# A change to a kernel

A Trainium2 kernel in Tile for eight cores. Each change is traced through the code before it is run; then its result is given, and at the end why.

## The inputs

From the reference program:

~~~python
kernel_name = 'mk_adj_preln_d2_adj_r2_608ef7'
_drawn_inputs = setup_float32
def setup_float32(seed: int=0):
    np.random.seed(seed)
    _w = jnp.asarray
    def _rec_inputs():
        import jax
        import jax.numpy as jnp
        _gk = jax.random.key(0)
        x = -0.0002928 + 1 * jax.random.normal(jax.random.fold_in(_gk, 1), (4096, 256), jnp.float32)
        _a = jax.random.bernoulli(jax.random.fold_in(_gk, 2), 0.000976562, (4096, 4096))
        _a = jnp.logical_or(_a, jnp.swapaxes(_a, -1, -2))
        _a = jnp.logical_or(_a, jnp.eye(4096, dtype=bool))
        _af = _a.astype(jnp.float32)
        adj = _af
        return (x, adj)
    x, adj = _rec_inputs()
    def _L0_gnn_setup():
        import jax, jax.numpy as jnp
        import numpy as np
        N = 4096
        D = 256
        L = 2
        NEG_SLOPE = 0.01
        def _gat_layer(x, W, adj):
            proj = x @ W
            Wh, Ws = jnp.split(proj, 2, axis=-1)
            scores = Wh @ Ws.T
            a = jax.nn.softmax(scores, axis=-1) * adj
            out = a @ Wh
            out = out + x
            return jax.nn.leaky_relu(out, NEG_SLOPE)
        key = jax.random.key(0)
        k1, k2, k3 = jax.random.split(key, 3)
        inputs = jax.random.normal(k1, (N, D), dtype=jnp.float32)
        adj = jax.random.randint(k2, (N, N), 0, 2).astype(jnp.float32)
        W_stack = jax.random.normal(k3, (L, D, 2 * D), dtype=jnp.float32) * (1.0 / np.sqrt(D))
        return {'inputs': inputs, 'adj': adj, 'W_stack': W_stack}
    _L0_gnn_all = _L0_gnn_setup()
    _L0_gnn_in = {k: v for k, v in _L0_gnn_all.items() if k in ('W_stack',)}
    del _L0_gnn_all
    def _L1_gnn_setup():
        import jax, jax.numpy as jnp
        import numpy as np
        N = 4096
        IN_C = 256
        OUT_C = 256
        key = jax.random.key(0)
        k1, k2, k3 = jax.random.split(key, 3)
        adj_matrix = jax.random.uniform(k1, (N, N), dtype=jnp.float32)
        x = jax.random.uniform(k2, (N, IN_C), dtype=jnp.float32)
        weight = jax.random.uniform(k3, (IN_C, OUT_C), dtype=jnp.float32) / 4 - 0.125
        return {'x': x, 'adj_matrix': adj_matrix, 'weight': weight}
    _L1_gnn_all = _L1_gnn_setup()
    _L1_gnn_in = {k: v for k, v in _L1_gnn_all.items() if k in ('weight',)}
    del _L1_gnn_all
    return {'x': x, 'adj': adj, 'L0_gnn_W_stack': _L0_gnn_in['W_stack'], 'L1_gnn_weight': _L1_gnn_in['weight']}
def setup_float32(seed=0):
    import zlib
    import numpy as np
    out = dict(_drawn_inputs(seed))
    spreads = {}
    factors = {'L0_gnn_W_stack': 3.848}
    for name, (base, spread) in spreads.items():
        noise = np.random.default_rng([zlib.crc32(name.encode()), seed]).standard_normal(out[name].shape)
        drawn = base * np.exp(spread * noise) if base else spread * noise
        out[name] = jnp.asarray(drawn.astype(out[name].dtype))
    for name, factor in factors.items():
        out[name] = (out[name] * factor).astype(out[name].dtype)
    return out
def setup_inputs():
    return {k: jnp.asarray(v).astype(jnp.bfloat16) for k, v in setup_float32(0).items()}
~~~

## The kernel

This version passes the check below.

~~~python
from contextlib import ExitStack
import concourse.bass as bass
import concourse.tile as tile
from concourse import mybir
BF = mybir.dt.bfloat16
HF = mybir.dt.float16
F32 = mybir.dt.float32
AF = mybir.ActivationFunctionType
ALU = mybir.AluOpType
AX = mybir.AxisListType
ET = mybir.EngineType
N, D, R, T = 4096, 256, 8, 4
P = 128
EPS = 1e-5
SLOPE = 0.01
def input_shard_spec():
    rows = (("core_a", "core_b", "hbm"), None)
    return {"x": rows, "adj": rows}
def kernel(tc, ins, outs):
    nc = tc.nc
    out = outs[0]
    with ExitStack() as es_:
        pool = lambda name, bufs: es_.enter_context(tc.sbuf_pool(name=name, bufs=bufs))
        pspool = lambda name, bufs: es_.enter_context(tc.psum_pool(name=name, bufs=bufs))
        const, keep, work, ework = pool("const", 1), pool("keep", 1), pool("work", 2), pool("ework", 3)
        adjp, small, snd_p, hTp = pool("adjp", 4), pool("small", 3), pool("snd_p", 4), pool("hTp", 4)
        ps_s, ps_t, ps_o = pspool("ps_s", 4), pspool("ps_t", 2), pspool("ps_o", 2)
        kv = [[keep.tile([P, R, 512], HF, name=f"kv{l}_{c}") for c in range(T)] for l in range(2)]
        gg = [keep.tile([P, R, D], HF, name=f"gg{c}") for c in range(T)]
        og = [kv[0][c][:, 0:4, :].rearrange("p a (b f) -> p (a b) f", b=2).bitcast(BF) for c in range(T)]
        cc = es_.enter_context(tc.collective(
            replica_groups=[list(range(R))], shared_outs=[a[:] for a in (*kv[0], *kv[1], *gg)], sems=16,
        ))
        es_.enter_context(tc.manual_schedule(engines={ET.PE, ET.DVE, ET.Activation, ET.Pool, ET.SP}))
        nc.scalar.preload_act_table_set("natural_log_exp_and_others")
        x0 = keep.tile([P, T, D], BF, name="x0")
        nc.sync.dma_start(out=x0[:], in_=ins["x"].rearrange("(t p) d -> p t d", p=P))
        wst = [const.tile([P, 2, 512], BF, name=f"wst{l}") for l in range(2)]
        wv = ins["L0_gnn_W_stack"].rearrange("l (k p) e -> l p k e", p=P)
        nc.sync.dma_start(out=wst[0][:], in_=wv[0])
        adj = [None] * T
        def load_adj(t):
            adj[t] = adjp.tile([P, N], BF, name="adj")
            (nc.sync if t == 0 else nc.gpsimd).dma_start(out=adj[t][:], in_=ins["adj"][t * P:(t + 1) * P, :])
        load_adj(0)
        zw = const.tile([P, 512], BF, name="zw")
        nc.vector.memset(zw[:], 0.0)
        ident = const.tile([P, P], BF, name="ident")
        nc.gpsimd.memset(ident[:], 0.0)
        nc.gpsimd.affine_select(
            out=ident[:], in_=ident[:], compare_op=ALU.not_equal, fill=1.0, base=0,
            pattern=[[-1, P]], channel_multiplier=1,
        )
        identh = const.tile([P, P], HF, name="identh")
        nc.vector.tensor_copy(identh[:], ident[:])
        eps_t = const.tile([P, 1], F32, name="eps_t")
        nc.vector.memset(eps_t[:], EPS)
        warm = ps_o.tile([P, 512], F32, name="o")
        for _ in range(9):
            nc.tensor.matmul(warm[:], zw[:, 0:P], zw[:], start=True, stop=True)
        at = [[keep.tile([P, R, P], BF, name=f"at{t}_{c}") for c in range(T)] for t in range(T)]
        resid = [[keep.tile([P, D], HF, name=f"res{l}_{t}") for t in range(T)] for l in range(2)]
        xr = [keep.tile([P, D], F32, name=f"xr{t}") for t in range(T)]
        qt = [[keep.tile([P, 2, P], HF, name=f"qt{l}_{t}") for t in range(T)] for l in range(2)]
        yown = [keep.tile([P, D], HF, name=f"yown{t}") for t in range(T)]
        dinv = keep.tile([P, T], F32, name="dinv")
        ldinv = keep.tile([P, T], F32, name="ldinv")
        deg = keep.tile([P, T], F32, name="deg")
        degh = keep.tile([P, T, 4], F32, name="degh")
        def bcast(dst, src, sem):
            dst = dst if isinstance(dst, bass.AP) else dst[:]
            inc = cc.remote_dma_broadcast_einops(dst, src[:], remote_sem=cc.sems[sem], repeat="R p f -> S p R f")
            cc.wait_inc(cc.sems[sem], inc, acquire=[dst])
        def proj_a(l, t, early=False):
            tp = ps_s.tile([P, 2, P], HF, name="s") if early else ps_o.tile([P, 2, P], HF, name="o")
            for k in range(2):
                nc.tensor.transpose(tp[:, k, :], resid[l][t][:, k * P:(k + 1) * P], identh[:])
            hT = hTp.tile([P, 2, P], HF, name="hT")
            if early:
                nc.vector.tensor_copy(hT[:], tp[:])
            else:
                nc.scalar.activation(out=hT[:], in_=tp[:], func=AF.Copy)
            return hT
        def proj_b(l, t, hT):
            pj = ps_o.tile([P, 512], F32, name="o")
            for k in range(2):
                nc.tensor.matmul(pj[:, 0:D], hT[:, k, :], wst[l][:, k, 0:D], start=k == 0, stop=k == 1)
            for m in range(2):
                for k in range(2):
                    nc.tensor.matmul(
                        pj[:, D + m * P:D + (m + 1) * P], wst[l][:, k, D + m * P:D + (m + 1) * P], hT[:, k, :],
                        start=k == 0, stop=k == 1,
                    )
            snd = snd_p.tile([P, 512], HF, name="snd")
            nc.scalar.activation(out=snd[:], in_=pj[:], func=AF.Copy)
            bcast(kv[l][t], snd, l * T + t)
            return snd
        def proj_c(l, t, snd):
            tq = ps_o.tile([P, 2, P], HF, name="o")
            for k in range(2):
                nc.tensor.transpose(tq[:, k, :], snd[:, k * P:(k + 1) * P], identh[:])
            nc.scalar.activation(out=qt[l][t][:], in_=tq[:], func=AF.Copy)
        def adj_tr(t, c, dve=False):
            tp = ps_t.tile([P, R, P], BF, name="tp")
            for r in range(R):
                o = r * 512 + c * P
                nc.tensor.transpose(tp[:, r, :], adj[t][:, o:o + P], ident[:])
            if dve:
                nc.vector.tensor_copy(at[t][c][:], tp[:])
            else:
                nc.scalar.activation(out=at[t][c][:], in_=tp[:], func=AF.Copy)
        mv = small.tile([P, T, 2], F32, name="mv0")
        lv = small.tile([P, T], F32, name="lv0")
        sc = small.tile([P, T], F32, name="sc0")
        cent = [work.tile([P, D], F32, name="f32p" if t % 2 else "f32w") for t in range(T)]
        def ln_bn(t):
            bst = small.tile([P, 6], F32, name="ln_st")
            nc.vector.bn_stats(out=bst[:], in_=x0[:, t, :])
            nc.vector.bn_aggr(out=mv[:, t, :], in_=bst[:])
        def ln_rstd(a, b):
            nc.scalar.activation(out=lv[:, a:b], in_=mv[:, a:b, 1], func=AF.Ln, bias=eps_t[:])
            nc.scalar.activation(out=sc[:, a:b], in_=lv[:, a:b], func=AF.Exp, scale=-0.5)
        def ln_cent(t):
            nc.vector.tensor_scalar(
                out=cent[t][:], in0=x0[:, t, :], scalar1=mv[:, t, 0:1], scalar2=0.0, op0=ALU.subtract, op1=ALU.max
            )
        def ln_mul(t):
            nc.vector.tensor_scalar(out=resid[0][t][:], in0=cent[t][:], scalar1=sc[:, t:t + 1], scalar2=None, op0=ALU.mult)
        ln_bn(0)
        ln_rstd(0, 1)
        ln_cent(0)
        ln_bn(1)
        ln_mul(0)
        hT0 = proj_a(0, 0, True)
        ln_bn(2)
        ln_bn(3)
        ln_rstd(1, T)
        snds = [proj_b(0, 0, hT0)]
        load_adj(1)
        for t in range(1, T):
            ln_cent(t)
        for t in range(1, T):
            ln_mul(t)
        hTs = [proj_a(0, t, True) for t in range(1, T)]
        proj_c(0, 0, snds[0])
        snds += [proj_b(0, t, hTs[t - 1]) for t in range(1, T)]
        nc.gpsimd.dma_start(out=wst[1][:], in_=wv[1])
        load_adj(2)
        wg = const.tile([P, 2, D], BF, name="wg")
        nc.gpsimd.dma_start(out=wg[:], in_=ins["L1_gnn_weight"].rearrange("(k p) e -> p k e", p=P))
        load_adj(3)
        adj_tr(0, 0)
        adj_tr(0, 1, True)
        da = [keep.tile([P, D], F32, name=f"da{t}") for t in range(1, T)]
        def degree_dve(t, h):
            junk = const.tile([P, 1024], BF, name="djunk")
            nc.vector.tensor_scalar(
                out=junk[:], in0=adj[t][:, h * 1024:(h + 1) * 1024], scalar1=1.0, scalar2=0.0,
                op0=ALU.mult, op1=ALU.add, accum_out=degh[:, t, h:h + 1],
            )
        def degree_ops(t):
            a = da[t - 1]
            yield lambda: nc.gpsimd.tensor_tensor(out=a[:], in0=adj[t][:, 0:D], in1=adj[t][:, D:2 * D], op=ALU.add)
            for b in range(2, N // D):
                yield lambda b=b: nc.gpsimd.tensor_tensor(out=a[:], in0=a[:], in1=adj[t][:, b * D:(b + 1) * D], op=ALU.add)
        st = {}
        def s_stage(l, t, c):
            s = [ps_s.tile([P, 512], F32, name="s") for _ in range(2)]
            if (l, t) not in st:
                st[l, t] = dict(nm=small.tile([P, T], F32, name="nm"), ls=small.tile([P, 2 * T], F32, name="ls"), obs=[], n=0)
            d = st[l, t]
            i = d["n"]
            d["n"] += 1
            nm = d["nm"]
            hm = small.tile([P, 2], F32, name="hm")
            for h in range(2):
                for k in range(2):
                    nc.tensor.matmul(
                        s[h][:], qt[l][t][:, k, :],
                        kv[l][c][:, h * 4:(h + 1) * 4, D + k * P:D + (k + 1) * P], start=k == 0, stop=k == 1,
                    )
                nc.vector.reduce_max(hm[:, h:h + 1], s[h][:], axis=AX.X, negate=True)
            nc.vector.tensor_tensor(out=nm[:, i:i + 1], in0=hm[:, 0:1], in1=hm[:, 1:2], op=ALU.min)
            e = [ework.tile([P, 512], HF, name=f"e{h}") for h in range(2)]
            for h in range(2):
                nc.scalar.activation(
                    out=e[h][:], in_=s[h][:], func=AF.Exp, bias=nm[:, i:i + 1], accum_out=d["ls"][:, h * T + i:h * T + i + 1]
                )
            return e
        def t_stage(l, t, c, e):
            tp = ps_t.tile([P, R, P], HF, name="tp")
            for r in range(R):
                nc.tensor.transpose(tp[:, r, :], e[r // 4][:, (r % 4) * P:(r % 4 + 1) * P], identh[:])
            pt = ework.tile([P, R, P], HF, name="pt")
            nc.vector.tensor_tensor(out=pt[:], in0=tp[:], in1=at[t][c][:], op=ALU.mult)
            return pt
        def o_stage(l, t, c, pt):
            o = ps_o.tile([P, D], F32, name="o")
            for r in range(R):
                nc.tensor.matmul(o[:], pt[:, r, :], kv[l][c][:, r, 0:D], start=r == 0, stop=r == R - 1)
            obs = st[l, t]["obs"]
            if len(obs) < T - 1:
                ob = work.tile([P, D], F32, name=f"ob{len(obs)}")
                nc.scalar.activation(out=ob[:], in_=o[:], func=AF.Copy)
                obs.append(ob)
                return None
            return o
        def weights_a(l, t):
            d = st[l, t]
            d["nmin"] = small.tile([P, 1], F32, name="nmin")
            nc.vector.tensor_reduce(out=d["nmin"][:], in_=d["nm"][:], axis=AX.X, op=ALU.min)
            d["w"] = small.tile([P, 2, T], F32, name="w")
            for h in range(2):
                nc.scalar.activation(out=d["w"][:, h, :], in_=d["nm"][:], func=AF.Exp, scale=-1.0, bias=d["nmin"][:])
        def weights_b(l, t):
            d = st[l, t]
            junk = small.tile([P, 2 * T], F32, name="junk")
            lt = small.tile([P, 1], F32, name="lt")
            nc.vector.scalar_tensor_tensor(
                out=junk[:], in0=d["w"][:].rearrange("p h c -> p (h c)"), scalar=1.0, in1=d["ls"][:],
                op0=ALU.mult, op1=ALU.mult, accum_out=lt[:],
            )
            rl = small.tile([P, 1], F32, name="rl")
            nc.vector.reciprocal(rl[:], lt[:])
            wl = small.tile([P, T], F32, name="wl")
            nc.vector.tensor_scalar(out=wl[:], in0=d["w"][:, 0, :], scalar1=rl[:], scalar2=None, op0=ALU.mult)
            d["wl"] = wl
            d["acc"] = resid[l][t]
        def partial(l, t, i):
            d = st[l, t]
            na = hTp.tile([P, D], F32, name="acc")
            if (l, t) == (1, T - 1):
                nc.vector.scalar_tensor_tensor(
                    out=na[:], in0=d["obs"][i][:], scalar=d["wl"][:, i:i + 1], in1=d["acc"][:], op0=ALU.mult, op1=ALU.add
                )
            else:
                ob = d["obs"][i]
                nc.gpsimd.tensor_scalar(
                    out=ob[:], in0=ob[:], scalar1=d["wl"][:, i:i + 1], scalar2=0.0, op0=ALU.mult, op1=ALU.add
                )
                nc.gpsimd.tensor_tensor(out=na[:], in0=ob[:], in1=d["acc"][:], op=ALU.add)
            d["acc"] = na
        def finish(l, t, o):
            d = st[l, t]
            pre = work.tile([P, D], F32, name="f32p")
            nc.vector.scalar_tensor_tensor(
                out=pre[:], in0=o[:], scalar=d["wl"][:, T - 1:T], in1=d["acc"][:], op0=ALU.mult, op1=ALU.add
            )
            if l == 0:
                nc.vector.scalar_tensor_tensor(out=resid[1][t][:], in0=pre[:], scalar=SLOPE, in1=pre[:], op0=ALU.mult, op1=ALU.max)
                return
            xo = work.tile([P, D], F32, name="f32w")
            if t == T - 1:
                nc.vector.scalar_tensor_tensor(out=xo[:], in0=pre[:], scalar=SLOPE, in1=pre[:], op0=ALU.mult, op1=ALU.max)
                nc.vector.tensor_tensor(out=xr[t][:], in0=xo[:], in1=x0[:, t, :], op=ALU.add)
            else:
                nc.scalar.activation(out=xo[:], in_=pre[:], func=AF.Relu, scale=1.0 - SLOPE)
                nc.gpsimd.tensor_scalar(out=pre[:], in0=pre[:], scalar1=SLOPE, scalar2=0.0, op0=ALU.mult, op1=ALU.add)
                nc.gpsimd.tensor_tensor(out=pre[:], in0=pre[:], in1=x0[:, t, :], op=ALU.add)
                nc.gpsimd.tensor_tensor(out=xr[t][:], in0=xo[:], in1=pre[:], op=ALU.add)
        def finish_f(t):
            d = st[1, t]
            bst = small.tile([P, 6], F32, name="ln_st")
            nc.vector.bn_stats(out=bst[:], in_=xr[t][:])
            mv = small.tile([P, 2], F32, name="g_mv")
            nc.vector.bn_aggr(out=mv[:], in_=bst[:])
            lv = small.tile([P, 1], F32, name="g_lv")
            nc.scalar.activation(out=lv[:], in_=mv[:, 1:2], func=AF.Ln, bias=eps_t[:])
            sc = small.tile([P, 1], F32, name="g_sc")
            nc.scalar.activation(out=sc[:], in_=lv[:], func=AF.Exp, scale=-0.5, bias=ldinv[:, t:t + 1])
            d["g"] = (mv, sc)
        def finish_g(t):
            mv, sc = st[1, t]["g"]
            nb = small.tile([P, 1], F32, name="g_nb")
            nc.vector.scalar_tensor_tensor(out=nb[:], in0=mv[:, 0:1], scalar=-1.0, in1=sc[:], op0=ALU.mult, op1=ALU.mult)
            g = work.tile([P, D], HF, name="g")
            nc.scalar.activation(out=g[:], in_=xr[t][:], func=AF.Relu, scale=sc[:], bias=nb[:])
            return g
        def y_a(t, g):
            tp = ps_o.tile([P, 2, P], HF, name="o")
            for k in range(2):
                nc.tensor.transpose(tp[:, k, :], g[:, k * P:(k + 1) * P], identh[:])
            gT = hTp.tile([P, 2, P], HF, name="hT")
            nc.scalar.activation(out=gT[:], in_=tp[:], func=AF.Copy)
            return gT
        def y_b(t, gT):
            py = ps_o.tile([P, D], F32, name="o")
            for k in range(2):
                nc.tensor.matmul(py[:], gT[:, k, :], wg[:, k, :], start=k == 0, stop=k == 1)
            nc.scalar.activation(out=yown[t][:], in_=py[:], func=AF.Copy)
            bcast(gg[t], yown[t], 8 + t)
        order = ((0, 0), (1, 0), (0, 1), (1, 1), (0, 2), (1, 2), (0, 3), (2, 0), (1, 3), (2, 1), (2, 2), (2, 3))
        items = [(l, *a) for l in range(2) for a in (*order, *((3, c) for c in range(T)))]
        last_of = {(l, t): max(n for n, i in enumerate(items) if i[:2] == (l, t)) for l in range(2) for t in range(T)}
        zt = [None] * T
        def z_own(t):
            zt[t] = ps_s.tile([P, D], F32, name="s")
            nc.tensor.matmul(zt[t][:], identh[:], yown[t][:], start=True, stop=False)
        def z_part(t, c):
            for r in range(R):
                nc.tensor.matmul(
                    zt[t][:], at[t][c][:, r, :], gg[c][:, r, :], start=False, stop=c == T - 1 and r == R - 1
                )
        def z_fin(t):
            rl = work.tile([P, D], F32, name="f32w")
            nc.scalar.activation(out=rl[:], in_=zt[t][:], func=AF.Relu, scale=dinv[:, t:t + 1])
            fo = work.tile([P, D], BF, name="fo")
            nc.vector.tensor_tensor(out=fo[:], in0=rl[:], in1=xr[t][:], op=ALU.add)
            bcast(og[t], fo, 12 + t)
            nc.sync.dma_start(out=out.rearrange("(r t p) d -> t p r d", r=R, t=T)[t], in_=og[t])
        dq = [op for t in range(1, T) for op in degree_ops(t)]
        aq = [(t, c) for t in range(2, T) for c in range(T)]
        NI = len(items)
        es, pts = {}, {}
        stages = []
        degree_dve(0, 0)
        degree_dve(0, 1)
        es[0] = s_stage(*items[0])
        adj_tr(0, 2)
        proj_c(0, 1, snds[1])
        for n in range(NI + 2):
            prev = n - 2
            lt_prev = items[prev][:2] if prev >= 0 and last_of[items[prev][:2]] == prev else None
            lt_mid = items[n - 1][:2] if 1 <= n <= NI and last_of[items[n - 1][:2]] == n - 1 else None
            lt_cur = items[n][:2] if n < NI and last_of[items[n][:2]] == n else None
            if lt_cur:
                weights_a(*lt_cur)
            if n == 1:
                pts[n] = t_stage(*items[n], es.pop(n))
            if n + 1 < NI:
                es[n + 1] = s_stage(*items[n + 1])
            ready, stages = stages, []
            for kind, t_, arg in ready:
                if kind == "a":
                    stages.append(("b", t_, proj_a(1, t_)))
                elif kind == "b":
                    stages.append(("c", t_, proj_b(1, t_, arg)))
                elif kind == "c":
                    proj_c(1, t_, arg)
                elif kind == "f":
                    stages.append(("g", t_, finish_f(t_)))
                elif kind == "g":
                    stages.append(("ya", t_, finish_g(t_)))
                elif kind == "ya":
                    stages.append(("yb", t_, y_a(t_, arg)))
                else:
                    y_b(t_, arg)
            if lt_cur:
                weights_b(*lt_cur)
                partial(*lt_cur, 0)
            if lt_mid:
                partial(*lt_mid, 1)
            if prev >= 0:
                o = o_stage(*items[prev], pts.pop(prev))
                if o is not None:
                    partial(*lt_prev, 2)
                    finish(*lt_prev, o)
                    stages.append(("af"[lt_prev[0]], lt_prev[1], None))
            if n < NI and n != 1:
                pts[n] = t_stage(*items[n], es.pop(n))
            if n == 0:
                adj_tr(0, 3, True)
                adj_tr(1, 0)
                proj_c(0, 2, snds[2])
                proj_c(0, 3, snds[3])
                degree_dve(0, 2)
                degree_dve(0, 3)
            if n in (1, 2, 3):
                adj_tr(1, n)
            if n >= 5 and aq:
                adj_tr(*aq.pop(0))
            for _ in range(3):
                if dq and n >= 3:
                    dq.pop(0)()
            if n == 21:
                nc.vector.reduce_sum(deg[:, 0:1], degh[:, 0, :], axis=AX.X)
                for t in range(1, T):
                    nc.vector.reduce_sum(deg[:, t:t + 1], da[t - 1][:], axis=AX.X)
                d1 = small.tile([P, T], F32, name="d1")
                nc.scalar.activation(out=d1[:], in_=deg[:], func=AF.Ln, bias=1.0)
                nc.scalar.activation(out=dinv[:], in_=d1[:], func=AF.Exp, scale=-0.5)
                nc.vector.tensor_scalar(out=ldinv[:], in0=d1[:], scalar1=-0.5, scalar2=None, op0=ALU.mult)
        finish_f(T - 1)
        g3 = finish_g(T - 1)
        z_own(0)
        z_own(1)
        for c in range(2):
            z_part(0, c)
        gT3 = y_a(T - 1, g3)
        z_part(1, 0)
        y_b(T - 1, gT3)
        z_part(1, 1)
        for t in range(2):
            z_part(t, 2)
        z_own(2)
        z_own(3)
        for c in range(3):
            z_part(2, c)
        for t in range(3):
            z_part(t, 3)
            z_fin(t)
        for c in range(4):
            z_part(3, c)
        z_fin(3)
~~~

## The check

Each version is built for the chip and then run in the instruction-level simulator with its race detector on. The run must end, and the outputs must be finite and agree with the reference within bounds. A version can fail by a data race, a semaphore race, a deadlock, NaN or inf, wrong values, a read of memory that it has not written, or a refusal by the build. The simulator fills memory that was never written with NaN and refuses most reads of bytes that still belong to an earlier tile. Tile gives a tile its slot at its first write; tiles of one tag take their slots in the order in which the code first writes them, while other ready work may be reordered; a deadlock over slots is found when the kernel is built.

## Change 1, to the kernel above

~~~diff
--- before.py
+++ after.py
@@ -151,18 +151,17 @@
         load_adj(3)
         adj_tr(0, 0)
         adj_tr(0, 1, True)
-        da = [keep.tile([P, D], F32, name=f"da{t}") for t in range(1, T)]
+        djunk = const.tile([P, 1024], BF, name="djunk")
+        djunk2 = const.tile([P, 1024], BF, name="djunk2")
         def degree_dve(t, h):
-            junk = const.tile([P, 1024], BF, name="djunk")
             nc.vector.tensor_scalar(
-                out=junk[:], in0=adj[t][:, h * 1024:(h + 1) * 1024], scalar1=1.0, scalar2=0.0,
+                out=djunk[:], in0=adj[t][:, h * 1024:(h + 1) * 1024], scalar1=1.0, scalar2=0.0,
                 op0=ALU.mult, op1=ALU.add, accum_out=degh[:, t, h:h + 1],
             )
-        def degree_ops(t):
-            a = da[t - 1]
-            yield lambda: nc.gpsimd.tensor_tensor(out=a[:], in0=adj[t][:, 0:D], in1=adj[t][:, D:2 * D], op=ALU.add)
-            for b in range(2, N // D):
-                yield lambda b=b: nc.gpsimd.tensor_tensor(out=a[:], in0=a[:], in1=adj[t][:, b * D:(b + 1) * D], op=ALU.add)
+        def degree_act(t, h):
+            nc.scalar.activation(
+                out=djunk2[:], in_=adj[t][:, h * 1024:(h + 1) * 1024], func=AF.Copy, accum_out=degh[:, t, h:h + 1]
+            )
         st = {}
         def s_stage(l, t, c):
             s = [ps_s.tile([P, 512], F32, name="s") for _ in range(2)]
@@ -308,7 +307,7 @@
             nc.vector.tensor_tensor(out=fo[:], in0=rl[:], in1=xr[t][:], op=ALU.add)
             bcast(og[t], fo, 12 + t)
             nc.sync.dma_start(out=out.rearrange("(r t p) d -> t p r d", r=R, t=T)[t], in_=og[t])
-        dq = [op for t in range(1, T) for op in degree_ops(t)]
+        dq = [(t, h) for t in range(1, T) for h in range(4)]
         aq = [(t, c) for t in range(2, T) for c in range(T)]
         NI = len(items)
         es, pts = {}, {}
@@ -348,12 +347,12 @@
             if lt_cur:
                 weights_b(*lt_cur)
                 partial(*lt_cur, 0)
-            if lt_mid:
-                partial(*lt_mid, 1)
             if prev >= 0:
                 o = o_stage(*items[prev], pts.pop(prev))
+                if lt_mid:
+                    partial(*lt_mid, 1)
+                    partial(*lt_mid, 2)
                 if o is not None:
-                    partial(*lt_prev, 2)
                     finish(*lt_prev, o)
                     stages.append(("af"[lt_prev[0]], lt_prev[1], None))
             if n < NI and n != 1:
@@ -369,13 +368,10 @@
                 adj_tr(1, n)
             if n >= 5 and aq:
                 adj_tr(*aq.pop(0))
-            for _ in range(3):
-                if dq and n >= 3:
-                    dq.pop(0)()
-            if n == 21:
-                nc.vector.reduce_sum(deg[:, 0:1], degh[:, 0, :], axis=AX.X)
-                for t in range(1, T):
-                    nc.vector.reduce_sum(deg[:, t:t + 1], da[t - 1][:], axis=AX.X)
+            if dq and n >= 13:
+                degree_act(*dq.pop(0))
+            if n == 25:
+                nc.vector.reduce_sum(deg[:], degh[:], axis=AX.X)
                 d1 = small.tile([P, T], F32, name="d1")
                 nc.scalar.activation(out=d1[:], in_=deg[:], func=AF.Ln, bias=1.0)
                 nc.scalar.activation(out=dinv[:], in_=d1[:], func=AF.Exp, scale=-0.5)
~~~

### Trace

1. The diff, hunk by hunk.
 - Hunk 1 drops the three `da` tiles ([P, 256] F32), makes `djunk` one tile instead of one per call, and adds `djunk2` ([P, 1024] BF). `degree_ops` (Pool adds) becomes `degree_act`, an ACT Copy with `accum_out=degh[:, t, h:h + 1]`.
 - Hunk 2 makes `dq` a list of 12 (t, h) pairs.
 - Hunk 3 moves `partial(*lt_mid, 1)` behind `o_stage` and moves partial 2 from `lt_prev` to `lt_mid`.
 - Hunk 4 runs one `degree_act` per trip from n = 13, moves the block that forms `deg`, `d1`, `dinv` and `ldinv` from n = 21 to n = 25, and uses one reduce over all of `degh`.

2. Space and scratch. Per partition, 3 × 1024 bytes of `da` leave and 2048 bytes of `djunk2` arrive, so the footprint shrinks. `djunk` is written only by DVE, `djunk2` only by ACT, and nothing reads either. Repeated writes to each stay on one queue under Tile's tracked dependencies, so neither buffer creates an unordered pair.

3. Is the new ACT operation legal? Its input is `adj[t][:, h * 1024:(h + 1) * 1024]`, SBUF bf16. Its output is [P, 1024] bf16 in SBUF and its accumulator is one F32 column. The Trainium skill's page on activation tables states that the accumulator output adds the fp32 results along the free dimension and works with bf16 or fp32 and SBUF operands. The adjacency values are 0 and 1, so the sum is exact. For h = 3 the slice ends at 4096 = N, in bounds. All four `adj` tiles have their own slot (`adjp` has 4), so tile t is still present at trips 13 to 24.

4. Does every `degh` element get written before the reduce? Row 0 comes from `degree_dve(0, 0)` and `(0, 1)` before the loop and `(0, 2)`, `(0, 3)` at n = 0. Rows 1 to 3 need 12 ACT operations. Trip 13 takes (1, 0), trip 18 takes (2, 1), and trip 24 takes (3, 3). At n = 25 `dq` is empty and `nc.vector.reduce_sum(deg[:], degh[:], axis=AX.X)` turns [P, 4, 4] into [P, 4]. The producer count closes: 4 + 12 = 16.

5. Does partial 2 find its `obs[2]`? In layer 0 the item indices are t0: 0, 2, 4, 6; t1: 1, 3, 5, 8; t2: 7, 9, 10, 11; t3: 12 to 15. `lt_mid` is t0 at n = 7, where `o_stage` has run through item 5, so `obs` holds items 0, 2 and 4. For t2 at n = 12, `o_stage(items[10])` has just appended the third. For t3 at n = 16, item 14 has just been appended. In layer 1 the last case is n = 32 = NI, `lt_mid` = (1, 3), prev = 30; the guard `1 <= n <= NI` admits it and item 30 supplies `obs[2]`. `d["wl"]` was formed one trip earlier by `weights_b`. The index order holds in both layers.

6. Can the moved partials block a slot? Tag `acc` has 4 slots. For t0, partial 0 is at n = 6, partials 1 and 2 at n = 7, and `finish` at n = 8. For t1, partial 0 is at n = 8, taking the fourth slot, and partial 1 at n = 9 reuses the first, whose reader was t0's partial 1. Tag `ob1` has 2 slots, first written at n = 4 and 5 for t0 and t1; t2 needs one at n = 11, after t0's partial 1 at n = 7. `ob2` is consumed earlier than before. Lasts 6, 8, 11 and 15 are never adjacent, so `lt_mid` and `lt_prev` never coincide. No wait cycle follows from this hunk.

7. The moved block writes `ldinv` and `dinv`. Who reads them first? `dinv` is read by `z_fin`, after the loop, which is safe. `ldinv` is read in `finish_f`: `nc.scalar.activation(out=sc[:], in_=lv[:], func=AF.Exp, scale=-0.5, bias=ldinv[:, t:t + 1])`. When is the first `finish_f` issued?

8. Layer 1 starts at item 16, so (1, 0) ends at item 16 + 6 = 22. At n = 24, prev = 22, `o` is not None, `finish(1, 0, o)` runs, and `stages.append(("af"[lt_prev[0]], lt_prev[1], None))` adds ("f", 0, None). At n = 25, `ready, stages = stages, []` hands that entry to the `ready` loop, which calls `finish_f(0)`. That loop stands near the top of the trip body, ahead of `o_stage`, `t_stage` and the tail.

9. The write of `ldinv` is in the `if n == 25:` block at the tail of that same trip. So `finish_f(0)` reads `ldinv[:, 0:1]` before any instruction in code order has written it. With the block at n = 21 the write came four trips earlier. Is there any other writer of `ldinv`? The tile is created by `keep.tile([P, T], F32, name="ldinv")` with no memset, and the only writer is the `tensor_scalar` in the block.

10. Could execution order rescue it? The engines are under `manual_schedule`. The write depends on `d1`, which comes from an ACT Ln issued after `finish_f(0)`'s Exp on ACT. The Trainium skill's PSUM page states that the ScalarE queue is strict FIFO, so this Exp precedes that Ln, and the DVE write of `ldinv` follows the Ln. A dependency recorded from code order also gives the read no producer to wait for. The read meets bytes never written on every schedule.

11. Later readers: (1, 1) ends at item 24, `finish` is at n = 26 and `finish_f(1)` at n = 27, after the block. Only column 0 of `ldinv` is early. Had the bytes been taken as NaN, `sc`, then `g`, then `yown[0]` and the broadcast `gg[0]` would follow, but the unwritten read comes first.

12. Weighing: the degree arithmetic, the partial moves, and the slots close. The one certain fault is the read of `ldinv` in trip 25 ahead of its only write later in that trip. The forecast is a failure as a read of unwritten memory, with NaN as the downstream form of the same fault.

Verdict before the run: it reads memory that it has not written, or goes out of bounds (chance of passing: 3 in 100).

### Result

The version read memory that it had not written, or went out of bounds.

~~~text
concourse.bass_interp.WorkerFailure: Worker process crashed during simulation: 1 (exit code 1), 2 (exit code 1), 3 (exit code 1), 4 (exit code 1), 5 (exit code 1), 6 (exit code 1), 7 (exit code 1), 8 (exit code 1)
Worker 1 raised RuntimeError: Attempt to read data for sbuf tensor ldinv_214 (id: 67) accessed memory that's uninitialized
(The other workers' errors are in this exception's `raised`, and on stderr.)
~~~

## Trying a fix

Step 9 of the trace found this fault: trip 25 calls `finish_f(0)` before its tail makes the only write of `ldinv`. The message's `ldinv_214` is that tile, and all eight workers crash. The line at fault is `if n == 25:`; since trip 24 takes the last pair, its tail can hold the block.

~~~diff
--- before.py
+++ after.py
@@ -371,5 +371,5 @@
             if dq and n >= 13:
                 degree_act(*dq.pop(0))
-            if n == 25:
+            if n == 24:
                 nc.vector.reduce_sum(deg[:], degh[:], axis=AX.X)
                 d1 = small.tile([P, T], F32, name="d1")
~~~

Trips 13 to 24 take the twelve pairs, and trip 24 issues (3, 3) just above the block. The reduce thus sees all 16 columns of `degh`, and `ldinv` is written before trip 25 calls `finish_f(0)`. No tile or byte is added. The remaining risk is a fault that the crash hid, in the accumulating Copy or in the moved partials; their counts and slots close, so a pass is likely. Chance of passing: 94 in 100.

The patched version passed the check.

The pass confirms that `ldinv` is written before trip 25 reads it, and that no fault the crash hid fails the check; the patched version was not run on a chip. The patch cures the fault. It keeps all of the change except one trip of the block's delay, so the reduce now stands in the same trip as the last `degree_act`, directly behind it.

## Why change 1 failed

The rule is in the code and the check: a tile read as `ldinv` is, as an activation's bias, must be written before it is read in issue order, and a dependency recorded from code order can only order a read behind a write earlier in that order. Before the change `n == 21` kept the write four trips ahead of the first `finish_f`. A chip would be harmed too (not run): the code makes tile 0's Exp take a bias holding none of the computed degrees, and ScalarE's strict FIFO, a skill page's rule, keeps that Exp ahead of the Ln that forms `d1`.

The trace in hindsight. Step 8, closed by steps 9 and 10, decided it: `finish_f(0)` falls in trip 25, ahead of the block at that trip's tail. The recount agrees: lasts at 22 and 24, first `finish_f` at n = 25 and the second at n = 27, 12 pairs over trips 13 to 24. The later reads, columns 1 to 3, come after the write. The moved partials of steps 5 and 6 stand in the patched version, which passed; that settles them for the simulator only.

To carry over. When a block that produces a per-tile value is moved to a later trip of a software-pipelined loop, compute the trip and the position within the trip body of its first consumer; the same trip number is not enough if the consumer is issued nearer the top.
